# A change to a kernel

A Trainium2 kernel in Tile for eight cores. Each change is traced through the code before it is run; then its result is given, and at the end why.

## The inputs

From the reference program:

~~~python
kernel_name = 'mk_seq_preln_d1_jaxref_r8_80a1b8'
~~~

The reference program's inputs, by name, type and shape, before any split over the cores:

~~~text
L0_attn_x: bfloat16 [8, 512, 128]
L0_attn_Wq: bfloat16 [128, 128]
L0_attn_bq: bfloat16 [128]
L0_attn_Wk: bfloat16 [128, 128]
L0_attn_bk: bfloat16 [128]
L0_attn_Wv: bfloat16 [128, 128]
L0_attn_bv: bfloat16 [128]
L0_attn_Wo: bfloat16 [128, 128]
L0_attn_bo: bfloat16 [128]
L0_ffn_Wr: bfloat16 [8, 128]
L0_ffn_br: bfloat16 [8]
L0_ffn_W1: bfloat16 [8, 512, 128]
L0_ffn_b1: bfloat16 [8, 512]
L0_ffn_W2: bfloat16 [8, 128, 512]
L0_ffn_b2: bfloat16 [8, 128]
L0_ffn_gamma: bfloat16 [128]
L0_ffn_beta: bfloat16 [128]
~~~

## The kernel

This version passes the check below.

~~~python
import contextlib
import ml_dtypes
import numpy as np
import concourse.bass as bass
import concourse.tile as tile
from concourse import mybir
F32 = mybir.dt.float32
BF = mybir.dt.bfloat16
I32 = mybir.dt.int32
U32 = mybir.dt.uint32
ALU = mybir.AluOpType
AF = mybir.ActivationFunctionType
AX = mybir.AxisListType
ET = mybir.EngineType
PSUM = bass.MemoryType.PSUM
SCALE = float(1.0 / np.sqrt(8.0))
EPS = 1e-5
SAFE = 60.0
UNSCALED = (8,8,8,4)
def input_shard_spec():
    m = ("core_a", "core_b", "hbm")
    return {
        "L0_attn_x": (m, None, None),
        "L0_ffn_W1": (m, None, None),
        "L0_ffn_W2": (m, None, None),
        "L0_ffn_b1": (m, None),
    }
class Plan:
    CAPS = {"s": 3, "o": 3, "v": 2, "y": 2, "x": 8}
    QUEUES = ("PE", "ACT", "DVE", "POOL")
    def __init__(self, slots):
        self.slots, self.tasks, self.held = slots, [], {}
    def add(self, eng, dur, fn, deps=(), prio=0, cat=None, nb=1, slot=None):
        engs = (eng,) if isinstance(eng, str) else eng
        durs = (dur,) if isinstance(dur, (int, float)) else dur
        t = dict(engs=engs, durs=durs, fn=fn, deps=list(deps), prio=prio, cat=cat, nb=nb, slot=slot, users=[], fin=None, eng=None, n=len(self.tasks))
        self.tasks.append(t)
        return t
    @staticmethod
    def lat(a, b):
        if a == b:
            return 0 if a == "PE" else 130
        return 200 if a == "PE" else 180 if b == "PE" else 140
    def released(self, holder, k=0):
        if holder is None:
            return 0
        users = holder["users"][k:k + 1] if holder["cat"] == "s" else holder["users"]
        if holder["fin"] is None or any(u["fin"] is None for u in users):
            return None
        return max([holder["fin"]] + [u["fin"] + 180 for u in users])
    def run(self):
        free = dict.fromkeys(self.QUEUES, 0)
        slots = {c: [] for c in self.slots}
        banks = [(self.held.get(i), 0) for i in range(8)]
        todo = list(self.tasks)
        while todo:
            best = None
            for t in todo:
                if any(d["fin"] is None for d in t["deps"]):
                    continue
                at, pick = 0, []
                if t["slot"]:
                    h = slots[t["slot"]]
                    if len(h) >= self.slots[t["slot"]]:
                        at = self.released(h[-self.slots[t["slot"]]])
                        if at is None:
                            continue
                if t["cat"]:
                    known = sorted((r, i) for i, r in enumerate(self.released(*b) for b in banks) if r is not None)
                    if len(known) < t["nb"]:
                        continue
                    pick = [i for _, i in known[:t["nb"]]]
                    at = max(at, known[t["nb"] - 1][0])
                    mine = [self.released(*b) for b in banks if b[0] and b[0]["cat"] == t["cat"]]
                    cap = self.CAPS[t["cat"]]
                    if t["cat"] == "s" and t["prio"] < -3 + 30 * 0.001:
                        cap = 5
                    if t["cat"] == "o":
                        nxt = next((o for o in todo if o["cat"] == "s"), None)
                        cap = 6 if nxt is None else 3
                    over = len(mine) + t["nb"] - cap
                    if over > 0:
                        rel = sorted(r for r in mine if r is not None)
                        if len(rel) < over:
                            continue
                        at = max(at, rel[over - 1])
                opt = None
                for e, d in zip(t["engs"], t["durs"]):
                    es = self.QUEUES if e == "ALL" else () if e == "NET" else (e,)
                    b = max([at] + [free[x] for x in es] + [w["fin"] + self.lat(w["eng"], e) for w in t["deps"]])
                    if opt is None or b + d < opt[1]:
                        opt = (b, b + d, e, es)
                key = (opt[0], t["prio"], t["n"])
                if best is None or key < best[0]:
                    best = (key, t, opt, pick)
            assert best is not None, [t["n"] for t in todo]
            _, t, (b, f, e, es), pick = best
            t["start"], t["fin"], t["eng"], t["banks"] = b, f, e, pick
            for x in es:
                free[x] = f
            for k, i in enumerate(pick):
                banks[i] = (t, k)
            if t["slot"]:
                slots[t["slot"]].append(t)
            todo.remove(t)
        for t in sorted(self.tasks, key=lambda t: (t["start"], t["n"])):
            t["fn"](t)
def kernel(tc, ins, outs):
    nc = tc.nc
    out = outs[0]
    I = {k[3:]: v for k, v in ins.items()}
    x = I["attn_x"]
    V, G, A, T = nc.vector, nc.gpsimd, nc.scalar, nc.tensor
    tab = np.zeros((128, 280), np.float32)
    tab[:, 0:128] = np.eye(128)
    for p in range(128):
        tab[p, 128 + 8 * (p // 8):128 + 8 * (p // 8) + 8] = 1.0
        tab[p, 256 + p // 8] = 1.0
        tab[p, 272:280] = np.arange(8)
    tab_d = nc.inline_tensor(tab, name="tabd")
    idb_d = nc.inline_tensor(np.eye(128).astype(ml_dtypes.bfloat16), name="idbd")
    with contextlib.ExitStack() as st:
        cp = st.enter_context(tc.tile_pool(name="const", bufs=1))
        wk = st.enter_context(tc.tile_pool(name="work", bufs=4))
        wk3 = st.enter_context(tc.tile_pool(name="work3", bufs=4))
        wp = st.enter_context(tc.tile_pool(name="wprob", bufs=8))
        bank = st.enter_context(tc.tile_pool(name="bank", bufs=1, space=PSUM))
        B = [bank.tile([128, 512], F32, name=f"bank{i}") for i in range(8)]
        def view(i, shape=(128, 512), dt=F32):
            n = int(np.prod(shape[1:]))
            ap = B[i][:].bitcast(BF)[:, 0:n] if dt == BF else B[i][:, 0:n]
            return ap.rearrange("p (a b) -> p a b", b=shape[2]) if len(shape) == 3 else ap
        x_sb = cp.tile([128, 4, 128], BF, name="x_sb")
        nc.sync.dma_start(out=x_sb[:, 0:2, :], in_=x[0, 0:256, :].rearrange("(p c) d -> p c d", p=128))
        nc.scalar.dma_start(out=x_sb[:, 2:4, :], in_=x[0, 256:512, :].rearrange("(c p) d -> p c d", p=128))
        identb = cp.tile([128, 128], BF, name="identb")
        nc.sync.dma_start(out=identb[:], in_=idb_d[:, :])
        wsm = cp.tile([128, 4, 128], BF, name="wsm")
        nc.sync.dma_start(out=wsm[:, 1, :], in_=I["attn_Wk"][:, :])
        nc.scalar.dma_start(out=wsm[:, 0, :], in_=I["attn_Wq"][:, :])
        A.preload_act_table_set("natural_log_exp_and_others")
        bqk = cp.tile([128, 2], BF, name="bqk")
        nc.gpsimd.dma_start(out=bqk[:, 1:2], in_=I["attn_bk"][:].rearrange("(p o) -> p o", o=1))
        nc.gpsimd.dma_start(out=bqk[:, 0:1], in_=I["attn_bq"][:].rearrange("(p o) -> p o", o=1))
        nc.sync.dma_start(out=wsm[:, 2, :], in_=I["attn_Wv"][:, :])
        cst = cp.tile([128, 280], F32, name="cst")
        nc.sync.dma_start(out=cst[:], in_=tab_d[:, :])
        W1s = cp.tile([128, 4, 128], BF, name="W1s")
        nc.sync.dma_start(out=W1s[:], in_=I["ffn_W1"][0].rearrange("(fi p) d -> p fi d", p=128))
        W2s = cp.tile([128, 512], BF, name="W2s")
        nc.sync.dma_start(out=W2s[:], in_=I["ffn_W2"][0])
        def bcast(name, ap, n):
            t = cp.tile([128, n], BF, name=name)
            nc.sync.dma_start(out=t[:], in_=ap.partition_broadcast(128))
            return t
        bvB = bcast("bvB", I["attn_bv"][:], 128)
        b1r = cp.tile([4, 128], BF, name="b1r")
        nc.sync.dma_start(out=b1r[:], in_=I["ffn_b1"][0].rearrange("(fi p) -> fi p", p=128))
        nc.sync.dma_start(out=wsm[:, 3, :], in_=I["attn_Wo"][:, :])
        wr = cp.tile([8, 128], BF, name="wr")
        nc.sync.dma_start(out=wr[:], in_=I["ffn_Wr"][:, :])
        br = cp.tile([8, 1], BF, name="br")
        nc.sync.dma_start(out=br[:], in_=I["ffn_br"][:].rearrange("(p o) -> p o", o=1))
        boB = bcast("boB", I["attn_bo"][:], 128)
        b2p = cp.tile([128, 128], BF, name="b2p")
        G.memset(b2p[:], 0.0)
        nc.sync.dma_start(out=b2p[0:8, :], in_=I["ffn_b2"][:, :])
        gammaB = bcast("gammaB", I["ffn_gamma"][:], 128)
        betaB = bcast("betaB", I["ffn_beta"][:], 128)
        identf = cst[:, 0:128]
        hmask = cst[:, 256:272]
        iota8 = cst[:, 272:280]
        warm = cp.tile([128, 512], BF, name="warm")
        V.memset(warm[:], 0.0)
        epst = cp.tile([128, 1], F32, name="epst")
        G.memset(epst[:], EPS)
        onesb = cp.tile([128, 128], BF, name="onesb")
        G.memset(onesb[:], 1.0)
        Va = cp.tile([128, 4, 16, 9], BF, name="Va")
        G.memset(Va[:], 1.0)
        mhalf = cp.tile([128, 1], F32, name="mhalf")
        G.memset(mhalf[:], -0.5)
        econst = cp.tile([128, 1], F32, name="econst")
        G.memset(econst[:], float(np.e))
        xas, rbps = [], []
        for i in range(4):
            t = cp.tile([128, 128], F32, name=f"xa{i}")
            G.memset(t[:, 127:128], 1.0)
            xas.append(t)
            t = cp.tile([128, 128], BF, name=f"rbp{i}")
            G.memset(t[:], 0.0)
            rbps.append(t)
        aslow = cp.tile([128, 4, 16, 8], BF, name="aslow")
        G.memset(aslow[:], 0.0)
        Kzs = [cp.tile([128, 512], BF, name=f"Kz{h}") for h in range(16)]
        ybufs = [cp.tile([128, 128], BF, name=f"yb{c}") for c in range(4)]
        everys = [cp.tile([64, 8, 256] if c > 1 else [128, 8, 128], BF, name=f"every{c}") for c in range(4)]
        wown = [cp.tile([128, 512], BF, name=f"wown{i}") for i in range(2)]
        W1T = cp.tile([128, 8, 512], BF, name="W1T")
        W2T = cp.tile([128, 8, 512], BF, name="W2T")
        cc = st.enter_context(tc.collective(replica_groups=[list(range(8))], shared_outs=[W1T[:], W2T[:]] + [e[:] for e in everys], sems=6))
        def share(i, dst, src, pairs=False):
            if pairs:
                cc.remote_dma_broadcast_einops(dst, src, remote_sem=cc.sems[i], repeat="R (p t) f -> S p R (t f)", sizes={"t": 2})
            else:
                cc.remote_dma_broadcast_einops(dst, src, remote_sem=cc.sems[i], repeat="R p f -> S p R f")
            cc.wait_inc(cc.sems[i], 16, acquire=[dst])
        st1 = cp.tile([128, 4, 6], F32, name="st1")
        mv1 = cp.tile([128, 4, 2], F32, name="mv1")
        rs1 = cp.tile([128, 4], F32, name="rs1")
        xn = cp.tile([128, 4, 128], BF, name="xn")
        bqkf = cp.tile([128, 2], F32, name="bqkf")
        G.tensor_copy(out=bqkf[:], in_=bqk[:])
        WT = cp.tile([128, 4, 128], BF, name="WT")
        xnT = cp.tile([128, 512], BF, name="xnT")
        KT = cp.tile([128, 512], BF, name="KT")
        QT = cp.tile([128, 512], BF, name="QT")
        with tc.manual_schedule(engines={ET.PE, ET.DVE, ET.Activation}):
            pd = view(7)
            for _ in range(7):
                T.matmul(pd, lhsT=warm[:, 0:128], rhs=warm[:], start=True, stop=True)
            for a in range(2):
                cs = slice(2 * a, 2 * a + 2)
                for c in (2 * a, 2 * a + 1):
                    V.bn_stats(out=st1[:, c, :], in_=x_sb[:, c, :])
                for c in (2 * a, 2 * a + 1):
                    V.bn_aggr(out=mv1[:, c, :], in_=st1[:, c, :])
                A.activation(rs1[:, cs], mv1[:, cs, 1], AF.Ln, bias=epst[:])
                A.activation(rs1[:, cs], rs1[:, cs], AF.Exp, scale=-0.5)
            pw = view(0, (128, 2, 128), BF)
            for i in range(2):
                T.transpose(pw[:, i, :], wsm[:, i, :], identb[:])
            A.copy(WT[:, 0:2, :], pw)
            pxs = []
            for a in range(2):
                px = view(1 + a, (128, 256), BF)
                pxs.append(px)
                for c in (2 * a, 2 * a + 1):
                    V.tensor_scalar(out=xn[:, c, :], in0=x_sb[:, c, :], scalar1=mv1[:, c, 0:1], scalar2=rs1[:, c:c + 1], op0=ALU.subtract, op1=ALU.mult)
                    T.transpose(px[:, 128 * (c % 2):128 * (c % 2) + 128], xn[:, c, :], identb[:])
            for a in range(2):
                V.tensor_copy(out=xnT[:, 256 * a:256 * a + 256], in_=pxs[a])
            pk = [view(i, (128, 256)) for i in (3, 5)]
            pq = [view(i, (128, 256)) for i in (4, 6)]
            for a in range(2):
                for o, i in ((pk, 1), (pq, 0)):
                    T.matmul(o[a], lhsT=WT[:, i, :], rhs=xnT[:, 256 * a:256 * a + 256], start=True, stop=True)
        W1p = cp.tile([128, 4, 128], BF, name="W1p")
        WrT = cp.tile([128, 8], F32, name="WrT")
        blkb = cp.tile([128, 128], BF, name="blkb")
        qsq = cp.tile([128, 2, 512], BF, name="qsq")
        unsafe_i = cp.tile([128, 1], I32, name="unsafe_i")
        xb = cp.tile([128, 4, 128], F32, name="xb")
        nmx = cp.tile([128, 2], F32, name="nmx")
        wrp = cp.tile([8, 128], F32, name="wrp")
        wrf = cp.tile([8, 128], F32, name="wrf")
        sfl = cp.tile([128, 1], BF, name="sfl")
        def slow(t):
            fl = nc.values_load(unsafe_i[0:1, 0:1], min_val=0, max_val=1, skip_runtime_bounds_check_because="0/1 flag")
            with tc.If(fl != 0):
                with tc.For_i(0, 16, 1) as h:
                    Ks = wk.tile([128, 512], BF, name="sKz")
                    V.tensor_scalar(out=Ks[:], in0=KT[:], scalar1=hmask[:, bass.ds(h, 1)], scalar2=None, op0=ALU.mult)
                    for c in range(4):
                        s = view(t["banks"][0])
                        T.matmul(s[:], lhsT=QT[:, c * 128:(c + 1) * 128], rhs=Ks[:], start=True, stop=True)
                        m = wk.tile([128, 1], F32, name="sm")
                        V.reduce_max(out=m[:], in_=s[:], axis=AX.X)
                        nm = wk.tile([128, 1], F32, name="snm")
                        V.tensor_scalar(out=nm[:], in0=m[:], scalar1=-SCALE, scalar2=None, op0=ALU.mult)
                        Ps = wk.tile([128, 512], BF, name="sP")
                        A.activation(Ps[:], s[:], AF.Exp, scale=SCALE, bias=nm[:])
                        pt = view(t["banks"][1], (128, 4, 128), BF)
                        for kt in range(4):
                            T.transpose(pt[:, kt, :], Ps[:, kt * 128:(kt + 1) * 128], identb[:])
                        PT = wk.tile([128, 4, 128], BF, name="sPT")
                        V.tensor_copy(out=PT[:], in_=pt[:])
                        o = view(t["banks"][2], (128, 9))
                        for kt in range(4):
                            T.matmul(o[:], lhsT=PT[:, kt, :], rhs=Va[:, kt, bass.ds(h, 1), :].rearrange("p o k -> p (o k)"), start=(kt == 0), stop=(kt == 3))
                        r = wk.tile([128, 1], F32, name="sr")
                        V.reciprocal(r[:], o[:, 8:9])
                        V.tensor_scalar(out=aslow[:, c, bass.ds(h, 1), :].rearrange("p o k -> p (o k)"), in0=o[:, 0:8], scalar1=r[:], scalar2=None, op0=ALU.mult)
        plan = Plan({"P": 8, "hs": 4})
        add = plan.add
        downs = []
        EITHER, RELU, WCP = ("DVE", "ACT"), (600, 480), (335, 480)
        H = {}
        def ps(key, t, shape=(128, 512), dt=F32):
            H[key] = view(t["banks"][0], shape, dt)
            return H[key]
        Qz = [cp.tile([128, 128], BF, name=f"Qz{h}") for h in range(16)]
        kts, qts = [], []
        for a in range(2):
            kts.append(add("ACT", 358, lambda _, a=a: A.activation(KT[:, 256 * a:256 * a + 256], pk[a], AF.Identity, bias=bqkf[:, 1:2]), prio=-9))
            if a == 0:
                qz = [add("DVE", 260, lambda _: V.tensor_scalar(out=Qz[0][:], in0=pq[0][:, 0:128], scalar1=bqkf[:, 0:1], scalar2=hmask[:, 0:1], op0=ALU.add, op1=ALU.mult), prio=-9)]
            qts.append(add("DVE", 393, lambda _, a=a: V.tensor_scalar(out=QT[:, 256 * a:256 * a + 256], in0=pq[a], scalar1=bqkf[:, 0:1], scalar2=None, op0=ALU.add), prio=(-8.9, 0.5)[a]))
            plan.held[3 + 2 * a] = dict(cat=None, fin=0, users=kts[-1:])
            plan.held[4 + 2 * a] = dict(cat=None, fin=0, users=([] if a else qz) + qts[-1:])
        t_kt, t_qt = kts[1], qts[1]
        for h in range(1, 16):
            qz.append(add("DVE", 160, lambda _, h=h: V.tensor_scalar(out=Qz[h][:], in0=QT[:, 0:128], scalar1=hmask[:, h:h + 1], scalar2=None, op0=ALU.mult), [qts[0]], prio=-1 + h * 0.4))
        masks = [add("DVE", 265, lambda _, h=h: V.tensor_scalar(out=Kzs[h][:], in0=KT[:], scalar1=hmask[:, h:h + 1], scalar2=None, op0=ALU.mult), [t_kt, qz[15]], prio=3 + h * 0.1) for h in range(16)]
        def f_pvv(t):
            pvv = ps("pvv", t, (128, 4, 128))
            for c in range(4):
                T.matmul(pvv[:, c, :], lhsT=xnT[:, c * 128:(c + 1) * 128], rhs=WT[:, 2, :], start=True, stop=True)
        def f_va(_):
            V.tensor_tensor(out=Va[:, :, :, 0:8], in0=H["pvv"][:].rearrange("p c (h e) -> p c h e", e=8),
                            in1=bvB[:].rearrange("p (h e) -> p h e", e=8).unsqueeze(1).to_broadcast([128, 4, 16, 8]), op=ALU.add)
        def f_pw2(i):
            return lambda t: T.transpose(ps("pw%d" % i, t, (128, 128), BF), wsm[:, i, :], identb[:])
        wo_here = add("NET", 800, lambda _: None)
        t_wt = {}
        for i in (2, 3):
            t = add("PE", 66, f_pw2(i), [wo_here] if i == 3 else [], prio=1 if i == 2 else 3, cat="o")
            t_wt[i] = add("DVE", 131, lambda _, i=i: V.tensor_copy(out=WT[:, i, :], in_=H["pw%d" % i]), [t], prio=0.1 if i == 2 else 3)
            t["users"] = [t_wt[i]]
        t_pvv = add("PE", 264, f_pvv, [t_wt[2]], prio=1, cat="o")
        t_va = add("DVE", 602, f_va, [t_pvv], prio=0.5)
        t_pvv["users"] = [t_va]
        def f_w1p(_):
            G.tensor_tensor(out=W1p[:, :, 0:127], in0=W1s[:, :, 0:127], in1=W1s[:, :, 127:128].to_broadcast([128, 4, 127]), op=ALU.subtract)
        def f_pb1(t):
            pb1 = ps("pb1", t, (128, 4), BF)
            T.transpose(pb1[:], b1r[:], identb[0:4, 0:4])
        def f_tr(i):
            def f(t):
                p = ps("pt%d" % i, t, (128, 4, 128), BF)
                for j in range(4):
                    T.transpose(p[:, j, :], W1p[:, j, :] if i == 0 else W2s[:, 128 * j:128 * j + 128], identb[:])
            return f
        def cpy(t, out, in_):
            if t["eng"] == "DVE":
                V.tensor_copy(out=out, in_=in_)
            else:
                A.copy(out, in_)
        t_w1p = add("POOL", 1105, f_w1p, prio=1)
        t_xb = add("POOL", 990, lambda _: G.tensor_tensor(out=xb[:], in0=x_sb[:], in1=boB[:].unsqueeze(1).to_broadcast([128, 4, 128]), op=ALU.add), prio=9)
        t_pb1 = add("PE", 13, f_pb1, prio=2, cat="o")
        t_pb1c = add("DVE", 70, lambda _: V.tensor_copy(out=W1p[:, :, 127], in_=H["pb1"][:]), [t_pb1], prio=2)
        t_pb1["users"] = [t_pb1c]
        for i in (1, 0):
            t = add("PE", 264, f_tr(i), [t_w1p, t_pb1c] if i == 0 else [], prio=2, cat="o")
            t_tr = t
            t2 = add(EITHER, WCP, lambda t, i=i: cpy(t, wown[i][:], H["pt%d" % i][:].rearrange("p i f -> p (i f)")), [t], prio=2)
            t["users"] = [t2]
            H["wtr", i] = t_tr
            t_sh = add("POOL", 150, lambda _, i=i: share(i, (W1T if i == 0 else W2T)[:], wown[i][:]), [t2], prio=0)
            H["sh", i] = add("NET", 5500, lambda _: None, [t_sh])
        t_bk = add("POOL", 230, lambda _: G.tensor_copy(out=blkb[:], in_=cst[:, 128:256]), prio=3)
        rm = []
        for i in range(2):
            t_q = add("POOL", 1107, lambda _, i=i: G.tensor_tensor(out=qsq[:, i, :], in0=(QT, KT)[i][:], in1=(QT, KT)[i][:], op=ALU.mult), prio=3)
            t_pn = add("PE", 264, lambda t, i=i: T.matmul(ps(("pn", i), t)[:], lhsT=blkb[:], rhs=qsq[:, i, :], start=True, stop=True), [t_bk, t_q], prio=3, cat="o")
            t_rm = add("DVE", 600, lambda _, i=i: V.reduce_max(out=nmx[:, i:i + 1], in_=H["pn", i][:], axis=AX.X), [t_pn], prio=3)
            t_pn["users"] = [t_rm]
            rm.append(t_rm)
        t = add("DVE", 70, lambda _: V.tensor_tensor(out=nmx[:, 0:1], in0=nmx[:, 0:1], in1=nmx[:, 1:2], op=ALU.mult), rm, prio=3)
        t = add("DVE", 70, lambda _: V.tensor_scalar(out=sfl[:], in0=nmx[:, 0:1], scalar1=(SAFE / SCALE) ** 2, scalar2=None, op0=ALU.is_le), [t], prio=3)
        t_pf = add("PE", 13, lambda t: T.matmul(ps("pf", t)[:, 0:1], lhsT=onesb[:], rhs=sfl[:], start=True, stop=True), [t], prio=3, cat="o")
        t_uns = add("DVE", 66, lambda _: V.tensor_scalar(out=unsafe_i[:], in0=H["pf"][:, 0:1], scalar1=127.5, scalar2=None, op0=ALU.is_lt), [t_pf], prio=3)
        t_pf["users"] = [t_uns]
        def f_wr(_):
            G.tensor_copy(out=wrf[:], in_=wr[:])
            G.tensor_scalar(out=wrp[:, 0:127], in0=wrf[:, 0:127], scalar1=wrf[:, 127:128], scalar2=None, op0=ALU.subtract)
            G.tensor_copy(out=wrp[:, 127:128], in_=br[:])
        t_wr = add("POOL", 1200, f_wr, prio=4)
        t_pwr = add("PE", 13, lambda t: T.transpose(ps("pwr", t, (128, 8))[:], wrp[:], identf[0:8, 0:8]), [t_wr], prio=4, cat="o")
        t_wrT = add("DVE", 73, lambda _: V.tensor_copy(out=WrT[:], in_=H["pwr"][:]), [t_pwr], prio=4)
        t_pwr["users"] = [t_wrT]
        def f_score(c, h):
            def f(t):
                s = ps(("sc", c, h), t, (128, 4, 128))
                for kt in range(4):
                    T.matmul(s[:, kt, :], lhsT=(Kzs[h] if c else KT)[:, kt * 128:(kt + 1) * 128], rhs=QT[:, c * 128:(c + 1) * 128] if c else Qz[h][:], start=True, stop=True)
            return f
        def f_exp(c, h):
            def f(_):
                P = H["P", c, h] = wp.tile([128, 4, 128], BF, name="P")
                A.activation(P[:], H["sc", c, h][:], AF.Exp, scale=SCALE)
            return f
        def f_pv(c, h):
            def f(t):
                if h == 0:
                    ps(("pv", c), t, (128, 16, 9))
                for kt in range(4):
                    T.matmul(H["pv", c][:, h, :], lhsT=H["P", c, h][:, kt, :], rhs=Va[:, kt, h, :], start=(kt == 0), stop=(kt == 3))
            return f
        def chain(c, last):
            N = {}
            p0 = 1 + c * 0.01
            def tile_(n, shape, dt=F32, pool=wk):
                N[n] = pool.tile(list(shape), dt, name=n)
                return N[n]
            def dve(dur, fn, deps, prio=p0):
                return add("DVE", dur, lambda _: fn(), deps, prio)
            pvt = H["t_pv", c]
            t_rec = dve(165, lambda: V.reciprocal(tile_("rec", (128, 16))[:], H["pv", c][:, :, 8]), [pvt])
            t_at = dve(202, lambda: V.tensor_tensor(out=tile_("at", (128, 16, 8), BF)[:], in0=H["pv", c][:, :, 0:8], in1=N["rec"][:].unsqueeze(2).to_broadcast([128, 16, 8]), op=ALU.mult), [t_rec])
            H["t_pv0", c]["users"] = [t_rec, t_at]
            t_cp = dve(202, lambda: V.copy_predicated(N["at"][:].rearrange("p h e -> p (h e)"), unsafe_i[:].to_broadcast([128, 128]), aslow[:, c].rearrange("p h e -> p (h e)")), [t_at, H["slow"]])
            def pe(dur, fn, deps, cat="o", prio=-4):
                return add("PE", dur, fn, deps, prio, cat=cat)
            t_pt = pe(66, lambda t: T.transpose(ps(("pt", c), t, (128, 128), BF)[:], N["at"][:].rearrange("p h e -> p (h e)"), identb[:]), [t_cp])
            t_aT = dve(131, lambda: V.tensor_copy(out=tile_("aT", (128, 128), BF)[:], in_=H["pt", c][:]), [t_pt])
            t_pt["users"] = [t_aT]
            t_po = pe(66, lambda t: T.matmul(ps(("po", c), t, (128, 128))[:], lhsT=N["aT"][:], rhs=WT[:, 3, :], start=True, stop=True), [t_aT, t_wt[3]])
            t_x1 = dve(202, lambda: V.tensor_tensor(out=tile_("x1", (128, 128))[:], in0=H["po", c][:], in1=xb[:, c, :], op=ALU.add), [t_po, t_xb])
            t_po["users"] = [t_x1]
            def ln(xname, pre, dep):
                t = dve(202, lambda: V.bn_stats(out=tile_(pre + "s6", (128, 6))[:], in_=N[xname][:]), [dep])
                t_mv = dve(75, lambda: V.bn_aggr(out=tile_(pre + "mv", (128, 2))[:], in_=N[pre + "s6"][:]), [t])
                if last:
                    t = add("ACT", 188, lambda _: A.activation(tile_(pre + "rt", (128, 1))[:], N[pre + "mv"][:, 1:2], AF.Ln, bias=epst[:]), [t_mv], -1)
                    t = add("ACT", 94, lambda _: A.activation(tile_(pre + "rs", (128, 1))[:], N[pre + "rt"][:], AF.Exp, scale=-0.5), [t], -1)
                else:
                    t = dve(69, lambda: V.tensor_scalar(out=tile_(pre + "rt", (128, 1))[:], in0=N[pre + "mv"][:, 1:2], scalar1=EPS, scalar2=None, op0=ALU.add), [t_mv])
                    t = add("POOL", 505, lambda _: G.tensor_tensor(out=tile_(pre + "rs", (128, 1))[:], in0=N[pre + "rt"][:], in1=mhalf[:], op=ALU.pow), [t], 0)
                return t_mv, t
            _, t_rs = ln("x1", "a", t_x1)
            xa = xas[c]
            t_xa = dve(256, lambda: V.tensor_scalar(out=xa[:, 0:127], in0=N["x1"][:, 0:127], scalar1=N["amv"][:, 0:1], scalar2=N["ars"][:], op0=ALU.subtract, op1=ALU.mult), [t_rs])
            t_xn2 = add("POOL", 763, lambda _: G.tensor_scalar(out=tile_("xn2", (128, 128))[:], in0=N["x1"][:], scalar1=N["amv"][:, 0:1], scalar2=N["ars"][:], op0=ALU.subtract, op1=ALU.mult), [t_rs], 3)
            t_x1b = add("POOL", 381, lambda _: G.tensor_tensor(out=tile_("x1b", (128, 128))[:], in0=N["x1"][:], in1=betaB[:], op=ALU.add), [t_x1], 4)
            t_pxa = pe(130, lambda t: T.transpose(ps(("pxa", c), t, (128, 128))[:], xa[:], identf), [t_xa])
            t_xaTb = dve(131, lambda: V.tensor_copy(out=tile_("xaTb", (128, 128), BF)[:], in_=H["pxa", c][:]), [t_pxa])
            t_xaT = dve(198, lambda: V.tensor_copy(out=tile_("xaT", (128, 128))[:], in_=H["pxa", c][:]), [t_xaTb])
            t_pxa["users"] = [t_xaT]
            t_pl = pe(30, lambda t: T.matmul(ps(("pl", c), t, (128, 8))[:], lhsT=N["xaT"][:], rhs=WrT[:], start=True, stop=True), [t_xaT, t_wrT])
            t_lg = dve(73, lambda: V.tensor_copy(out=tile_("lg", (128, 8))[:], in_=H["pl", c][:]), [t_pl])
            t_pl["users"] = [t_lg]
            t_mx = dve(77, lambda: V.max(out=tile_("mx", (128, 8))[:], in_=N["lg"][:]), [t_lg])
            t_nd = dve(69, lambda: V.tensor_tensor(out=tile_("nd", (128, 1))[:], in0=N["mx"][:, 1:2], in1=N["mx"][:, 0:1], op=ALU.subtract), [t_mx])
            if last:
                t_ex = add("ACT", 94, lambda _: A.activation(tile_("ex", (128, 1))[:], N["nd"][:], AF.Exp), [t_nd], -1)
            else:
                t_ex = add("POOL", 505, lambda _: G.tensor_tensor(out=tile_("ex", (128, 1))[:], in0=econst[:], in1=N["nd"][:], op=ALU.pow), [t_nd], 0)
            t_ix = dve(77, lambda: V.max_index(out=tile_("ix", (128, 8), U32)[:], in_max=N["mx"][:], in_values=N["lg"][:]), [t_mx])
            t_ixf = dve(70, lambda: V.tensor_copy(out=tile_("ixf", (128, 2))[:], in_=N["ix"][:, 0:2]), [t_ix])
            t_o1 = dve(130, lambda: V.tensor_scalar(out=tile_("o1", (128, 8))[:], in0=iota8, scalar1=N["ixf"][:, 1:2], scalar2=None, op0=ALU.is_equal), [t_ixf])
            t_od = dve(130, lambda: V.scalar_tensor_tensor(out=tile_("od", (128, 8))[:], in0=iota8, scalar=N["ixf"][:, 0:1], in1=N["o1"][:], op0=ALU.is_equal, op1=ALU.subtract), [t_o1])
            t_e1 = dve(69, lambda: V.tensor_scalar(out=tile_("e1", (128, 1))[:], in0=N["ex"][:], scalar1=1.0, scalar2=None, op0=ALU.add), [t_ex])
            t_w0 = dve(75, lambda: V.reciprocal(tile_("w0", (128, 1))[:], N["e1"][:]), [t_e1])
            rbp = rbps[c]
            t_rw = dve(130, lambda: V.scalar_tensor_tensor(out=tile_("rw", (128, 8))[:], in0=N["od"][:], scalar=N["w0"][:], in1=N["o1"][:], op0=ALU.mult, op1=ALU.add), [t_od, t_w0])
            t_rb = add("POOL", 100, lambda _: G.tensor_copy(out=rbp[:, 0:8], in_=N["rw"][:]), [t_rw], 2)
            q0 = 4 + c * 0.1
            t_prt = pe(66, lambda t: T.transpose(ps(("prt", c), t, (128, 128), BF)[:], rbp[:], identb[:]), [t_rb], prio=q0)
            t_rT = dve(131, lambda: V.tensor_copy(out=tile_("rT", (128, 128), BF)[:], in_=H["prt", c][:]), [t_prt], prio=q0)
            t_prt["users"] = [t_rT]
            npost = UNSCALED[c]
            t_z = t_xn2
            t_xr = {}
            if npost == 8:
                t_b2 = pe(66, lambda t: T.matmul(ps(("b2", c), t, (128, 128))[:], lhsT=N["rT"][:], rhs=b2p[:], start=True, stop=True), [t_rT], prio=q0)
                t_z = dve(202, lambda: V.tensor_tensor(out=tile_("z", (128, 128))[:], in0=H["b2", c][:], in1=N["xn2"][:], op=ALU.add), [t_b2, t_xn2], prio=q0)
                t_b2["users"] = [t_z]
            else:
                for a in range(npost, 8, 4):
                    es = list(range(a, min(a + 4, 8)))
                    def f_pr(t, es=es):
                        pr = ps(("pr", c, es[0]), t, (128, 4, 128))
                        for i, e in enumerate(es):
                            T.matmul(pr[:, i, :], lhsT=rbp[:, e:e + 1].to_broadcast([128, 128]), rhs=identb[:], start=True, stop=True)
                    def f_xr(es=es):
                        n = len(es)
                        xr = N["xr", es[0]] = wk.tile([128, 4, 128], BF, name=f"xr{es[0]}")
                        V.tensor_tensor(out=xr[:, 0:n, :], in0=H["pr", c, es[0]][:, 0:n, :], in1=N["xaTb"][:].unsqueeze(1).to_broadcast([128, n, 128]), op=ALU.mult)
                    t_pr = pe(67 * len(es), f_pr, [t_rb])
                    t = dve(70 + 133 * len(es), f_xr, [t_pr, t_xaTb])
                    t_pr["users"] = [t]
                    for i, e in enumerate(es):
                        t_xr[e] = (t, es[0], i)
                def f_b2(t):
                    ps(("Yp", c), t, (128, 128))
                    T.matmul(H["Yp", c][:], lhsT=N["rT"][:], rhs=b2p[:], start=True, stop=False, skip_group_check=True)
            groups = [list(range(a, min(a + 4, npost))) for a in range(0, npost, 4)]
            prev = None
            for e in range(8):
                def f_up(t, e=e):
                    hp = ps(("hp", c, e), t, (128, 4, 128))
                    for i in range(4):
                        T.matmul(hp[:, i, :], lhsT=W1T[:, e, 128 * i:128 * i + 128], rhs=N["xaTb"][:] if e < npost else N["xr", t_xr[e][1]][:, t_xr[e][2], :], start=True, stop=True)
                def f_relu(t, e=e):
                    hs = wk3.tile([128, 4, 128], BF, name="hs")
                    N["hs", e] = hs
                    if t["eng"] == "DVE":
                        V.tensor_scalar(out=hs[:], in0=H["hp", c, e][:], scalar1=0.0, scalar2=None, op0=ALU.max)
                    else:
                        A.activation(hs[:], H["hp", c, e][:], AF.Relu)
                grp = next((g for g in groups if e in g), [])
                if e == npost:
                    t_b2 = prev = pe(66, f_b2, [t_rT] + ([prev] if prev else []), "y", q0)
                def f_down(t, e=e, grp=grp):
                    if not grp:
                        for i in range(4):
                            T.matmul(H["Yp", c][:], lhsT=N["hs", e][:, i, :], rhs=W2T[:, e, 128 * i:128 * i + 128], start=False, stop=(e == 7 and i == 3), skip_group_check=True)
                        return
                    if e == grp[0]:
                        ps(("Y", c, e), t, (128, 4, 128))
                    for i in range(4):
                        T.matmul(H["Y", c, grp[0]][:, e - grp[0], :], lhsT=N["hs", e][:, i, :], rhs=W2T[:, e, 128 * i:128 * i + 128], start=(i == 0), stop=(i == 3))
                back = [downs[-4]] if len(downs) >= 4 else []
                t_up = pe(270, f_up, [t_xr[e][0] if e in t_xr else t_xaTb, H["sh", 0]] + back, "o", q0 + 0.01 * e + 0.005)
                t_re = add(EITHER, RELU, f_relu, [t_up], 2 + q0 + 0.01 * e, slot="hs")
                t_up["users"] = [t_re]
                t_dn = add("PE", 270, f_down, [t_re, H["sh", 1]] + ([prev] if prev else []), q0 + 0.01 * e, cat="y" if grp and e == grp[0] else None)
                t_re["users"] = [t_dn]
                downs.append(t_dn)
                prev = t_dn
                if grp and e == grp[0]:
                    t_own = t_dn
                if grp and e == grp[-1]:
                    for g in grp:
                        t_z = dve(263, lambda g=g, k=grp[0]: V.scalar_tensor_tensor(out=N["z"][:] if "z" in N else tile_("z", (128, 128))[:], in0=H["Y", c, k][:, g - k, :], scalar=N["rw"][:, g:g + 1], in1=N["xn2" if g == 0 and npost < 8 else "z"][:], op0=ALU.mult, op1=ALU.add), [t_dn, t_z, t_rw], prio=q0 - 2)
                        t_own["users"].append(t_z)
            if npost < 8:
                t_z = dve(202, lambda: V.tensor_tensor(out=N["z"][:] if npost else tile_("z", (128, 128))[:], in0=H["Yp", c][:], in1=N["z" if npost else "xn2"][:], op=ALU.add), [prev, t_z])
                t_b2["users"] = [t_z]
            t_mv, t_rs = ln("z", "b", t_z)
            t_zc = dve(263, lambda: V.scalar_tensor_tensor(out=tile_("zc", (128, 128))[:], in0=N["z"][:], scalar=N["bmv"][:, 0:1], in1=gammaB[:], op0=ALU.subtract, op1=ALU.mult), [t_mv])
            t_y = dve(263, lambda: V.scalar_tensor_tensor(out=ybufs[c][:], in0=N["zc"][:], scalar=N["brs"][:], in1=N["x1b"][:], op0=ALU.mult, op1=ALU.add), [t_zc, t_rs, t_x1b])
            def f_out(_):
                share(2 + c, everys[c][:], ybufs[c][:], c > 1)
                if c > 1:
                    dst = out[:, 128 * c:128 * c + 128, :].rearrange("b (p t) d -> p b (t d)", t=2)
                else:
                    dst = out[:, 0:256, :].rearrange("b (p c) d -> c p b d", c=2)[c]
                nc.sync.dma_start(out=dst, in_=everys[c][:])
            add("POOL", 150, f_out, [t_y], 0)
        H["slow"] = add("ALL", 1000, slow, [t_uns], prio=-9, cat="x", nb=3)
        for c in range(4):
            prev_pv = None
            for h in range(16):
                u = 16 * c + h
                t_s = add("PE", 270, f_score(c, h), [masks[h] if c else qz[h], t_kt, t_qt][:3 if c else 2] + ([t_s] if u else []), prio=-3 + u * 0.001, cat="s")
                t_e = add("ACT", 480, f_exp(c, h), [t_s] + [H["slow"]] * (u == 16), prio=-2 + u * 0.001, slot="P")
                t_s["users"].append(t_e)
                if u == 0:
                    for i in range(2):
                        H["wtr", i]["deps"].append(t_s)
                t_v = add("PE", 102, f_pv(c, h), [t_e, t_va] + ([prev_pv] if prev_pv else []), prio=0.5, cat="v" if h == 0 else None)
                t_e["users"] = [t_v]
                if h == 0:
                    H["t_pv0", c] = t_v
                prev_pv = t_v
                if u == 12:
                    H["t_pv6"] = t_v
            H["t_pv", c] = prev_pv
        H["slow"]["deps"].append(H["t_pv6"])
        for c in range(4):
            chain(c, c == 3)
        with tc.manual_schedule(engines={ET.PE, ET.DVE, ET.Activation, ET.Pool}):
            plan.run()
~~~

## The check

Each version is built for the chip and then run in the instruction-level simulator with its race detector on. The run must end, and the outputs must be finite and agree with the reference within bounds. A version can fail by a data race, a semaphore race, a deadlock, NaN or inf, wrong values, a read of memory that it has not written, or a refusal by the build. The simulator fills memory that was never written with NaN and refuses most reads of bytes that still belong to an earlier tile. Tile gives a tile its slot at its first write; tiles of one tag take their slots in the order in which the code first writes them, while other ready work may be reordered; a deadlock over slots is found when the kernel is built.

## Change 1, to the kernel above

~~~diff
--- before.py
+++ after.py
@@ -301,7 +301,7 @@
         t_kt, t_qt = kts[1], qts[1]
         for h in range(1, 16):
             qz.append(add("DVE", 160, lambda _, h=h: V.tensor_scalar(out=Qz[h][:], in0=QT[:, 0:128], scalar1=hmask[:, h:h + 1], scalar2=None, op0=ALU.mult), [qts[0]], prio=-1 + h * 0.4))
-        masks = [add("DVE", 265, lambda _, h=h: V.tensor_scalar(out=Kzs[h][:], in0=KT[:], scalar1=hmask[:, h:h + 1], scalar2=None, op0=ALU.mult), [t_kt, qz[15]], prio=3 + h * 0.1) for h in range(16)]
+        masks = [add("POOL" if h >= 16 else "DVE", 1105 if h >= 16 else 265, lambda _, h=h: (G if h >= 16 else V).tensor_scalar(out=Kzs[h][:], in0=KT[:], scalar1=hmask[:, h:h + 1], scalar2=None, op0=ALU.mult), [t_kt, qz[15]], prio=3 + h * 0.1) for h in range(16)]
         def f_pvv(t):
             pvv = ps("pvv", t, (128, 4, 128))
             for c in range(4):
@@ -349,18 +349,18 @@
             H["wtr", i] = t_tr
             t_sh = add("POOL", 150, lambda _, i=i: share(i, (W1T if i == 0 else W2T)[:], wown[i][:]), [t2], prio=0)
             H["sh", i] = add("NET", 5500, lambda _: None, [t_sh])
-        t_bk = add("POOL", 230, lambda _: G.tensor_copy(out=blkb[:], in_=cst[:, 128:256]), prio=3)
+        t_bk = add("POOL", 230, lambda _: G.tensor_copy(out=blkb[:], in_=cst[:, 128:256]), prio=-2)
         rm = []
         for i in range(2):
-            t_q = add("POOL", 1107, lambda _, i=i: G.tensor_tensor(out=qsq[:, i, :], in0=(QT, KT)[i][:], in1=(QT, KT)[i][:], op=ALU.mult), prio=3)
-            t_pn = add("PE", 264, lambda t, i=i: T.matmul(ps(("pn", i), t)[:], lhsT=blkb[:], rhs=qsq[:, i, :], start=True, stop=True), [t_bk, t_q], prio=3, cat="o")
-            t_rm = add("DVE", 600, lambda _, i=i: V.reduce_max(out=nmx[:, i:i + 1], in_=H["pn", i][:], axis=AX.X), [t_pn], prio=3)
+            t_q = add("POOL", 1107, lambda _, i=i: G.tensor_tensor(out=qsq[:, i, :], in0=(QT, KT)[i][:], in1=(QT, KT)[i][:], op=ALU.mult), prio=-2)
+            t_pn = add("PE", 264, lambda t, i=i: T.matmul(ps(("pn", i), t)[:], lhsT=blkb[:], rhs=qsq[:, i, :], start=True, stop=True), [t_bk, t_q], prio=-2, cat="o")
+            t_rm = add("DVE", 600, lambda _, i=i: V.reduce_max(out=nmx[:, i:i + 1], in_=H["pn", i][:], axis=AX.X), [t_pn], prio=-2)
             t_pn["users"] = [t_rm]
             rm.append(t_rm)
-        t = add("DVE", 70, lambda _: V.tensor_tensor(out=nmx[:, 0:1], in0=nmx[:, 0:1], in1=nmx[:, 1:2], op=ALU.mult), rm, prio=3)
-        t = add("DVE", 70, lambda _: V.tensor_scalar(out=sfl[:], in0=nmx[:, 0:1], scalar1=(SAFE / SCALE) ** 2, scalar2=None, op0=ALU.is_le), [t], prio=3)
-        t_pf = add("PE", 13, lambda t: T.matmul(ps("pf", t)[:, 0:1], lhsT=onesb[:], rhs=sfl[:], start=True, stop=True), [t], prio=3, cat="o")
-        t_uns = add("DVE", 66, lambda _: V.tensor_scalar(out=unsafe_i[:], in0=H["pf"][:, 0:1], scalar1=127.5, scalar2=None, op0=ALU.is_lt), [t_pf], prio=3)
+        t = add("DVE", 70, lambda _: V.tensor_tensor(out=nmx[:, 0:1], in0=nmx[:, 0:1], in1=nmx[:, 1:2], op=ALU.mult), rm, prio=-2)
+        t = add("DVE", 70, lambda _: V.tensor_scalar(out=sfl[:], in0=nmx[:, 0:1], scalar1=(SAFE / SCALE) ** 2, scalar2=None, op0=ALU.is_le), [t], prio=-2)
+        t_pf = add("PE", 13, lambda t: T.matmul(ps("pf", t)[:, 0:1], lhsT=onesb[:], rhs=sfl[:], start=True, stop=True), [t], prio=-2, cat="o")
+        t_uns = add("DVE", 66, lambda _: V.tensor_scalar(out=unsafe_i[:], in0=H["pf"][:, 0:1], scalar1=127.5, scalar2=None, op0=ALU.is_lt), [t_pf], prio=-2)
         t_pf["users"] = [t_uns]
         def f_wr(_):
             G.tensor_copy(out=wrf[:], in_=wr[:])
@@ -546,7 +546,7 @@
                 if h == 0:
                     H["t_pv0", c] = t_v
                 prev_pv = t_v
-                if u == 12:
+                if u == 6:
                     H["t_pv6"] = t_v
             H["t_pv", c] = prev_pv
         H["slow"]["deps"].append(H["t_pv6"])
~~~

### Trace

1. The diff, in order.
 - `masks`: engine, duration and callable become conditional on `h >= 16`; touches `Kzs[h]`, `KT`, `hmask`.
 - `t_bk`: priority 3 becomes -2; writes `blkb` from `cst` on POOL.
 - `t_q`, `t_pn`, `t_rm` for i = 0, 1: priority 3 becomes -2; these touch `qsq`, `QT`, `KT`, one "o" bank each, and `nmx`.
 - The `nmx` product, `sfl`, `t_pf` and `t_uns`: priority 3 becomes -2; these touch `nmx`, `sfl`, one "o" bank and `unsafe_i`.
 - `H["t_pv6"]` is taken at u = 6 instead of u = 12; it is a dependency of `H["slow"]`, which takes three banks.
 No tile, shape, semaphore or pool tag is added.

2. Masks. Could a Pool instruction now write some `Kzs[h]`? The list runs `for h in range(16)`, so h = 0, 7 and 15 all make `h >= 16` false. Engine stays "DVE", duration 265, callable `V`. The hunk has no effect.

3. What a priority decides. `run` picks the least `key = (opt[0], t["prio"], t["n"])`, that is start time, then priority, then creation number. The callables are then emitted by `sorted(self.tasks, key=lambda t: (t["start"], t["n"]))`. Emission order is therefore modelled start order. A dependency listed in `deps` keeps a reader after its writer; a task with no `deps`, bank or slot is placed by engine time and that key alone. Tile's tracking works on the instructions as traced, so it does not make a read emitted before the only write wait for that write.

4. Dependencies of the re-ranked tasks.
 - `t_pn` has `[t_bk, t_q]`.
 - `t_rm` has `[t_pn]`.
 - The product has `rm`; `sfl` and `t_pf` follow through `[t]`; `t_uns` has `[t_pf]`.
 - `t_bk` has none, but reads `cst`, which a DMA loads in code before the plan; that closes `t_bk`.
 - `t_q` is `add("POOL", 1107, lambda _, i=i: G.tensor_tensor(out=qsq[:, i, :], in0=(QT, KT)[i][:], ...), prio=...)`, with no `deps`, although it reads all 512 columns of `QT` (i = 0) or `KT` (i = 1).
 Question: does the start time still place those reads after the writes?

5. The writers. `QT` is written only by the two `qts` tasks: DVE, 393 each, columns 0:256 and 256:512, priorities -8.9 and 0.5, no deps. `KT` is written only by the two `kts` tasks: ACT, 358 each, priority -9. `QT` is otherwise only created by `cp.tile` and has no memset.
 On ACT, `kts[0]` runs 0 to 358 and `kts[1]` 358 to 716. On DVE the tasks free of deps are `qz[0]` (260, -9), `qts[0]` and `qts[1]`; `qz[0]` wins at 0 and ends at 260. `qts[0]` then starts at 260 and ends at 653.
 After it, `qz` h = 1, 2, 3 have priorities -0.6, -0.2 and 0.2, ahead of 0.5, each 160 long. Their dependency on `qts[0]` is on the same engine, so `lat("DVE", "DVE")` is 130 and they become ready at 783. `qts[1]` has no deps and can start at 653, a smaller start than 783. Start time ranks before priority, so `qts[1]` starts at 653 unless another DVE task with an earlier or equal key intervenes. At the latest it follows a few short tasks.

6. POOL before the change, as a check on that arithmetic. At time 0 the tasks without deps are `t_w1p` (1), `t_xb` (9), `t_bk` (3), two `t_q` (3) and `t_wr` (4). `t_w1p` wins and runs 0 to 1105, `t_bk` can start at 1105 and `t_q` for i = 0 at 1335 or later. Both `QT` writers start near 260 and 653, both `KT` writers at 0 and 358. All four are emitted earlier, so the missing deps did no harm: `t_w1p` held the Pool queue long enough.

7. POOL after the change. At time 0 `t_bk` has priority -2 and beats `t_w1p` at 1. Both `t_q` also have -2, but their n is larger, so `t_bk` runs 0 to 230.
 At 230 the candidates are `t_q` for i = 0 (-2), i = 1 (-2, larger n), `t_w1p` (1), `t_wr` (4) and `t_xb` (9). Could a `share` task at priority 0 get in? It needs a copy of `H["pt..."]`, whose transpose depends on the first score task, which needs `kts[1]` ending at 716. None is ready, and 0 would lose to -2 anyway. `t_q` for i = 0 therefore starts at 230 and ends at 1337; i = 1 starts at 1337.

8. Emission order around 230. Start 0: `kts[0]`, `qz[0]`, `t_bk`. Start 230: the read of `QT[:]` by `t_q` i = 0. Start 260: the first write of `QT`, columns 0:256. Later still: columns 256:512.
 The read is emitted before either write. Could an earlier phase have filled `QT`? The earlier `manual_schedule` block writes `xnT`, `xn` and `WT` and leaves the projections in `pk` and `pq`; nothing writes `QT`. All 512 columns are unwritten when read in traced order. Pool is among the final block's engines, so the emitted order is the kept one there, and tracking would only make the `QT` writes wait on this read.

9. `t_q` for i = 1 starts at 1337, after `KT` writes at 0 and 358, so the `KT` half closes. `qsq[:, 0, :]` would carry unwritten data into `t_pn`, `nmx`, `sfl` and `unsafe_i`, but that lies downstream of the bad read.

10. The u = 6 hunk. `slow` reads `KT`, `QT`, `Va` and `unsafe_i`. `H["t_pv6"]` at u = 6 follows `t_va` through its PV deps, `t_uns` is a dep, and the first score requires `t_kt`. Its `QT` dependency for c = 0 is only through `qts[0]`, but `qts[1]` was placed far earlier by time. The exp at u = 16 still waits for `H["slow"]`, so `slow` cannot precede itself through u = 6. No cycle appears.

11. Weighing. The mask hunk is inert and the slow-path move shows no fault. The priority hunk moves a dependency-free read of `QT` to modelled time 230, ahead of the first write at 260, by a fixed computation that involves no run-time variation. The expected first failure is a read of memory never written; NaN in the safety flag would only be its consequence.

Verdict before the run: it reads memory that it has not written, or goes out of bounds (chance of passing: 3 in 100).

### Result

The version read memory that it had not written, or went out of bounds.

~~~text
concourse.bass_interp.WorkerFailure: Worker process crashed during simulation: 1 (exit code 1), 2 (exit code 1), 3 (exit code 1), 4 (exit code 1), 5 (exit code 1), 6 (exit code 1), 7 (exit code 1), 8 (exit code 1)
Worker 1 raised RuntimeError: Attempt to read data for sbuf tensor QT_224 (id: 72) accessed memory that's uninitialized
(The other workers' errors are in this exception's `raised`, and on stderr.)
~~~

## Trying a fix

Step 8 found this fault: the message's `QT_224` (id: 72) is the `QT` that `t_q` for i = 0 reads, reported by worker 1. A repair must make both `t_q` tasks follow every writer of their operand; naming `qts` and `kts` as `deps` does so and keeps the new priorities.

~~~diff
--- before.py
+++ after.py
@@ -353,5 +353,5 @@
         rm = []
         for i in range(2):
-            t_q = add("POOL", 1107, lambda _, i=i: G.tensor_tensor(out=qsq[:, i, :], in0=(QT, KT)[i][:], in1=(QT, KT)[i][:], op=ALU.mult), prio=-2)
+            t_q = add("POOL", 1107, lambda _, i=i: G.tensor_tensor(out=qsq[:, i, :], in0=(QT, KT)[i][:], in1=(QT, KT)[i][:], op=ALU.mult), (qts, kts)[i], prio=-2)
             t_pn = add("PE", 264, lambda t, i=i: T.matmul(ps(("pn", i), t)[:], lhsT=blkb[:], rhs=qsq[:, i, :], start=True, stop=True), [t_bk, t_q], prio=-2, cat="o")
             t_rm = add("DVE", 600, lambda _, i=i: V.reduce_max(out=nmx[:, i:i + 1], in_=H["pn", i][:], axis=AX.X), [t_pn], prio=-2)
~~~

Both halves of `QT` and `KT` are now emitted before the squares, whatever the priorities. The Pool queue takes `t_w1p` at 230 while the `QT` writers finish, so the squares and the safety flag come later in the plan. The remaining risk is the earlier `slow`, which needs three free banks and all queues; no exp before u = 16 waits for it, and no cycle appears. A second hidden fault seems unlikely. Chance of passing: 90 in 100.

The patched version passed the check.

The run confirms that naming the writers cures the fault, with the raised priorities and the u = 6 hunk left in; the patched version was not run on a chip. No hunk was tested alone. It gives up the Pool start of `t_q` at 230. The forecast's "while the `QT` writers finish" is false: `t_w1p` ends at 1335, `qts[1]` at 1657. Its "the squares" come later holds only for the `QT` square, which moves from 230 to 2442. The `KT` square is ready first and starts at 1335, where change 1 had it at 1337. The two squares thus end at 3549 in the plan, as in the passing kernel. No other printed reader needs the same mend.

## Why change 1 failed

The code decides this: emission follows modelled start, and with the writers on other queues only `deps`, directly or through a chain, keep `t_q` behind them whatever the modelled times; Tile's tracking adds no wait that binds a read to a write traced later.

In the passing kernel the entry was missing too. `t_w1p` (priority 1) held Pool until 1105 and `t_bk` until 1335, after both `QT` writes had started.

A chip would be harmed too, by the code (not run): the program's order puts the read first, so `qsq[:, 0, :]`, and through it `unsafe_i`, would come from leftover bytes and the guard that selects the slow path would be meaningless. An output need not go wrong for every leftover.

The trace in hindsight. Steps 7 and 8 decided it, and they hold.

Step 5 holds only through its "unless": tasks with an earlier key do intervene. `t_wt[2]` is ready at 266 with priority 0.1 and takes 653 to 784. `qz` 1, 2 and 3 (-0.6, -0.2, 0.2) follow to 1264, where `qts[1]` starts, ending at 1657. Step 6 drops that reserve and is false in "near 260 and 653"; the true starts are 260 and 1264, so the passing margin before 1335 was 71. Its conclusion that all four writes are emitted earlier still holds. It is also false in "`t_w1p` held the Pool queue long enough": `t_w1p` ends at 1105, before 1264, and only `t_bk` after it kept Pool busy past the second write's start. The first result settles that an earlier phase had not filled `QT`. The patched version, which still takes `H["t_pv6"]` at u = 6, agrees with step 10 that this move shows no fault.

To carry over. When a change raises the priority of tasks in a planner that emits by modelled start time, check that every writer of what a moved task reads is emitted before the plan, is reached through its `deps` directly or in a chain, or is certain to be placed before such a dependency on one queue, as `kts[0]` is before `kts[1]`. A missing order may have been hidden by a busy queue.
